# Second expert layer's normalisation scales computed during the attention phase and kept in a shared work strip

A Trainium2 kernel in raw Bass, reviewed for correctness before it was run.

## The reference

~~~python
import numpy as np
import jax
import jax.numpy as jnp
def _softmax(x, axis=-1):
    return jax.nn.softmax(x, axis=axis)
def _gelu(x):
    return jax.nn.gelu(x, approximate=True)
def _silu(x):
    return jax.nn.silu(x)
def _sigmoid(x):
    return jax.nn.sigmoid(x)
def _layernorm(x, axis=-1, eps=1e-05):
    m = jnp.mean(x, axis=axis, keepdims=True)
    v = jnp.var(x, axis=axis, keepdims=True)
    return (x - m) / jnp.sqrt(v + eps)
def _scatter_add(tgt, idx, src, axis=0):
    return tgt.at[idx].add(src)
def _segment_sum(src, seg, n):
    return jax.ops.segment_sum(src, seg, n)
kernel_name = 'mk_hybrid_d1_jaxref_r4_37da21'
def setup_inputs(seed: int=0):
    np.random.seed(seed)
    _w = jnp.asarray
    def _L0_attn_a_setup():
        import jax, jax.numpy as jnp
        import numpy as np
        HEADS = 8
        DIM_HEAD = 64
        SCALE = DIM_HEAD ** (-0.5)
        key = jax.random.key(seed)
        k1, k2, k3, k4 = jax.random.split(key, 4)
        B, N, C = (4, 4096, 256)
        x = jax.random.normal(k1, (B, N, C), dtype=jnp.float32)
        Wqkv = jax.random.normal(k2, (C, DIM_HEAD * 3), dtype=jnp.float32) * C ** (-0.5)
        Wout = jax.random.normal(k3, (DIM_HEAD, C), dtype=jnp.float32) * DIM_HEAD ** (-0.5)
        bout = jax.random.normal(k4, (C,), dtype=jnp.float32) * 0.01
        return {'x': x, 'Wqkv': Wqkv, 'Wout': Wout, 'bout': bout}
    _L0_attn_a_in = _L0_attn_a_setup()
    def _L0_attn_b_setup():
        import jax, jax.numpy as jnp
        import numpy as np
        B, T, C = (4, 512, 256)
        key = jax.random.key(seed)
        ks = jax.random.split(key, 9)
        s = 1.0 / np.sqrt(C)
        return {'x': jax.random.normal(ks[0], (B, T, C), dtype=jnp.float32), 'Wq': jax.random.uniform(ks[1], (C, C), jnp.float32, -s, s), 'bq': jax.random.uniform(ks[2], (C,), jnp.float32, -s, s), 'Wk': jax.random.uniform(ks[3], (C, C), jnp.float32, -s, s), 'bk': jax.random.uniform(ks[4], (C,), jnp.float32, -s, s), 'Wv': jax.random.uniform(ks[5], (C, C), jnp.float32, -s, s), 'bv': jax.random.uniform(ks[6], (C,), jnp.float32, -s, s), 'Wo': jax.random.uniform(ks[7], (C, C), jnp.float32, -s, s), 'bo': jax.random.uniform(ks[8], (C,), jnp.float32, -s, s)}
    _L0_attn_b_in = _L0_attn_b_setup()
    def _L0_ffn_setup():
        import jax, jax.numpy as jnp
        import numpy as np
        from jax.scipy.linalg import expm
        B, S, D, E, K, NROT = (2, 512, 256, 8, 2, 3)
        EPS = 1e-05
        def _gelu(x):
            return jax.nn.gelu(x, approximate=False)
        def _forward(x, ln_gamma, ln_beta, abel_w, abel_b, moe_gate_w, moe_gate_b, ew1, eb1, ew2, eb2, gens, gc_w, gc_b):
            residual = x
            mu = jnp.mean(x, axis=-1, keepdims=True)
            var = jnp.mean((x - mu) ** 2, axis=-1, keepdims=True)
            xn = (x - mu) * jax.lax.rsqrt(var + EPS) * ln_gamma + ln_beta
            abel_out = _gelu(xn @ abel_w + abel_b)
            logits = xn @ moe_gate_w + moe_gate_b
            topw, topi = jax.lax.top_k(logits, K)
            topw = jax.nn.softmax(topw, axis=-1)
            w_dense = jnp.sum(jax.nn.one_hot(topi, E, dtype=xn.dtype) * topw[..., None], axis=-2)
            h = _gelu(jnp.einsum('bsd,edh->ebsh', xn, ew1) + eb1[:, None, None, :])
            eo = jnp.einsum('ebsh,ehd->ebsd', h, ew2) + eb2[:, None, None, :]
            moe_out = jnp.einsum('ebsd,bse->bsd', eo, w_dense)
            for i in range(NROT):
                moe_out = moe_out @ expm(gens[i])
            combined = jnp.concatenate([abel_out, moe_out], axis=-1)
            gate = jax.nn.sigmoid(combined @ gc_w + gc_b)
            mixed = abel_out * (1.0 - gate) + moe_out * gate
            return residual + mixed
        key = jax.random.key(seed)
        ks = jax.random.split(key, 16)
        sc = 0.02
        x = jax.random.normal(ks[0], (B, S, D), jnp.float32)
        ln_gamma = 1.0 + sc * jax.random.normal(ks[1], (D,), jnp.float32)
        ln_beta = sc * jax.random.normal(ks[2], (D,), jnp.float32)
        abel_w = sc * jax.random.normal(ks[3], (D, D), jnp.float32)
        abel_b = sc * jax.random.normal(ks[4], (D,), jnp.float32)
        moe_gate_w = sc * jax.random.normal(ks[5], (D, E), jnp.float32)
        moe_gate_b = sc * jax.random.normal(ks[6], (E,), jnp.float32)
        ew1 = sc * jax.random.normal(ks[7], (E, D, 2 * D), jnp.float32)
        eb1 = sc * jax.random.normal(ks[8], (E, 2 * D), jnp.float32)
        ew2 = sc * jax.random.normal(ks[9], (E, 2 * D, D), jnp.float32)
        eb2 = sc * jax.random.normal(ks[10], (E, D), jnp.float32)
        g = sc * jax.random.normal(ks[11], (NROT, D, D), jnp.float32)
        gens = 0.5 * (g - jnp.swapaxes(g, -1, -2))
        gc_w = sc * jax.random.normal(ks[12], (2 * D, 1), jnp.float32)
        gc_b = sc * jax.random.normal(ks[13], (1,), jnp.float32)
        return dict(x=x, ln_gamma=ln_gamma, ln_beta=ln_beta, abel_w=abel_w, abel_b=abel_b, moe_gate_w=moe_gate_w, moe_gate_b=moe_gate_b, ew1=ew1, eb1=eb1, ew2=ew2, eb2=eb2, gens=gens, gc_w=gc_w, gc_b=gc_b)
    _L0_ffn_in = _L0_ffn_setup()
    _d = {'L0_attn_a_x': _L0_attn_a_in['x'], 'L0_attn_a_Wqkv': _L0_attn_a_in['Wqkv'], 'L0_attn_a_Wout': _L0_attn_a_in['Wout'], 'L0_attn_a_bout': _L0_attn_a_in['bout'], 'L0_attn_b_Wq': _L0_attn_b_in['Wq'], 'L0_attn_b_bq': _L0_attn_b_in['bq'], 'L0_attn_b_Wk': _L0_attn_b_in['Wk'], 'L0_attn_b_bk': _L0_attn_b_in['bk'], 'L0_attn_b_Wv': _L0_attn_b_in['Wv'], 'L0_attn_b_bv': _L0_attn_b_in['bv'], 'L0_attn_b_Wo': _L0_attn_b_in['Wo'], 'L0_attn_b_bo': _L0_attn_b_in['bo'], 'L0_ffn_ln_gamma': _L0_ffn_in['ln_gamma'], 'L0_ffn_ln_beta': _L0_ffn_in['ln_beta'], 'L0_ffn_abel_w': _L0_ffn_in['abel_w'], 'L0_ffn_abel_b': _L0_ffn_in['abel_b'], 'L0_ffn_moe_gate_w': _L0_ffn_in['moe_gate_w'], 'L0_ffn_moe_gate_b': _L0_ffn_in['moe_gate_b'], 'L0_ffn_ew1': _L0_ffn_in['ew1'], 'L0_ffn_eb1': _L0_ffn_in['eb1'], 'L0_ffn_ew2': _L0_ffn_in['ew2'], 'L0_ffn_eb2': _L0_ffn_in['eb2'], 'L0_ffn_gens': _L0_ffn_in['gens'], 'L0_ffn_gc_w': _L0_ffn_in['gc_w'], 'L0_ffn_gc_b': _L0_ffn_in['gc_b']}
    _x0 = _d['L0_attn_a_x']
    _d['L0_attn_a_x'] = jax.random.normal(jax.random.fold_in(jax.random.key(seed), 1), (2, 2048, 256), dtype=_x0.dtype)
    del _x0
    return _d
def reference(L0_attn_a_x, L0_attn_a_Wqkv, L0_attn_a_Wout, L0_attn_a_bout, L0_attn_b_Wq, L0_attn_b_bq, L0_attn_b_Wk, L0_attn_b_bk, L0_attn_b_Wv, L0_attn_b_bv, L0_attn_b_Wo, L0_attn_b_bo, L0_ffn_ln_gamma, L0_ffn_ln_beta, L0_ffn_abel_w, L0_ffn_abel_b, L0_ffn_moe_gate_w, L0_ffn_moe_gate_b, L0_ffn_ew1, L0_ffn_eb1, L0_ffn_ew2, L0_ffn_eb2, L0_ffn_gens, L0_ffn_gc_w, L0_ffn_gc_b):
    def _L0_attn_a_ref(x, Wqkv, Wout, bout):
        import jax, jax.numpy as jnp
        import numpy as np
        HEADS = 8
        DIM_HEAD = 64
        SCALE = DIM_HEAD ** (-0.5)
        B, N, C = x.shape
        h = HEADS
        d = DIM_HEAD // h
        qkv = x @ Wqkv
        q, k, v = jnp.split(qkv, 3, axis=-1)
        to_heads = lambda t: t.reshape(B, N, h, d).transpose(0, 2, 1, 3)
        q = to_heads(q) * SCALE
        k = jax.nn.softmax(to_heads(k), axis=-1)
        v = to_heads(v)
        context = jnp.einsum('bhnd,bhne->bhde', k, v)
        out = jnp.einsum('bhnd,bhde->bhne', q, context)
        out = out.transpose(0, 2, 1, 3).reshape(B, N, h * d)
        return out @ Wout + bout
    def _L0_attn_b_ref(x, Wq, bq, Wk, bk, Wv, bv, Wo, bo):
        import jax, jax.numpy as jnp
        import numpy as np
        B, T, C = (4, 512, 256)
        Bs, Ts, Cs = x.shape
        Q = x @ Wq.T + bq
        K = x @ Wk.T + bk
        V = x @ Wv.T + bv
        scale = 1.0 / jnp.sqrt(jnp.asarray(Cs, x.dtype))
        scores = jnp.einsum('btc,bsc->bts', Q, K) * scale
        causal = jnp.tril(jnp.ones((Ts, Ts), dtype=bool))[None]
        scores = jnp.where(causal, scores, jnp.asarray(-jnp.inf, x.dtype))
        w = jax.nn.softmax(scores, axis=-1)
        out = jnp.einsum('bts,bsc->btc', w, V)
        return out @ Wo.T + bo
    def _L0_ffn_ref(x, ln_gamma, ln_beta, abel_w, abel_b, moe_gate_w, moe_gate_b, ew1, eb1, ew2, eb2, gens, gc_w, gc_b):
        import jax, jax.numpy as jnp
        import numpy as np
        from jax.scipy.linalg import expm
        B, S, D, E, K, NROT = (2, 512, 256, 8, 2, 3)
        EPS = 1e-05
        def _gelu(x):
            return jax.nn.gelu(x, approximate=False)
        def _forward(x, ln_gamma, ln_beta, abel_w, abel_b, moe_gate_w, moe_gate_b, ew1, eb1, ew2, eb2, gens, gc_w, gc_b):
            residual = x
            mu = jnp.mean(x, axis=-1, keepdims=True)
            var = jnp.mean((x - mu) ** 2, axis=-1, keepdims=True)
            xn = (x - mu) * jax.lax.rsqrt(var + EPS) * ln_gamma + ln_beta
            abel_out = _gelu(xn @ abel_w + abel_b)
            logits = xn @ moe_gate_w + moe_gate_b
            topw, topi = jax.lax.top_k(logits, K)
            topw = jax.nn.softmax(topw, axis=-1)
            w_dense = jnp.sum(jax.nn.one_hot(topi, E, dtype=xn.dtype) * topw[..., None], axis=-2)
            h = _gelu(jnp.einsum('bsd,edh->ebsh', xn, ew1) + eb1[:, None, None, :])
            eo = jnp.einsum('ebsh,ehd->ebsd', h, ew2) + eb2[:, None, None, :]
            moe_out = jnp.einsum('ebsd,bse->bsd', eo, w_dense)
            for i in range(NROT):
                moe_out = moe_out @ expm(gens[i])
            combined = jnp.concatenate([abel_out, moe_out], axis=-1)
            gate = jax.nn.sigmoid(combined @ gc_w + gc_b)
            mixed = abel_out * (1.0 - gate) + moe_out * gate
            return residual + mixed
        return _forward(x, ln_gamma, ln_beta, abel_w, abel_b, moe_gate_w, moe_gate_b, ew1, eb1, ew2, eb2, gens, gc_w, gc_b)
    x = L0_attn_a_x
    x = x + _L0_attn_a_ref(_layernorm(x, axis=-1), L0_attn_a_Wqkv, L0_attn_a_Wout, L0_attn_a_bout)
    x = x + _L0_ffn_ref(_layernorm(x, axis=-1), L0_ffn_ln_gamma, L0_ffn_ln_beta, L0_ffn_abel_w, L0_ffn_abel_b, L0_ffn_moe_gate_w, L0_ffn_moe_gate_b, L0_ffn_ew1, L0_ffn_eb1, L0_ffn_ew2, L0_ffn_eb2, L0_ffn_gens, L0_ffn_gc_w, L0_ffn_gc_b)
    x = x + _L0_attn_b_ref(_layernorm(x, axis=-1), L0_attn_b_Wq, L0_attn_b_bq, L0_attn_b_Wk, L0_attn_b_bk, L0_attn_b_Wv, L0_attn_b_bv, L0_attn_b_Wo, L0_attn_b_bo)
    x = x + _L0_ffn_ref(_layernorm(x, axis=-1), L0_ffn_ln_gamma, L0_ffn_ln_beta, L0_ffn_abel_w, L0_ffn_abel_b, L0_ffn_moe_gate_w, L0_ffn_moe_gate_b, L0_ffn_ew1, L0_ffn_eb1, L0_ffn_ew2, L0_ffn_eb2, L0_ffn_gens, L0_ffn_gc_w, L0_ffn_gc_b)
    return x
_drawn_inputs = setup_inputs
def setup_inputs(seed=0):
    import zlib
    import numpy as np
    out = dict(_drawn_inputs(seed))
    spreads = {}
    factors = {'L0_attn_a_bout': 8.0,
     'L0_attn_b_Wq': 8.0,
     'L0_attn_b_bq': 8.0,
     'L0_attn_b_Wk': 8.0,
     'L0_attn_b_bk': 8.0,
     'L0_attn_b_Wv': 8.0,
     'L0_attn_b_bv': 8.0,
     'L0_attn_b_Wo': 8.0,
     'L0_attn_b_bo': 8.0,
     'L0_ffn_ln_gamma': 8.0,
     'L0_ffn_ln_beta': 8.0,
     'L0_ffn_abel_b': 8.0,
     'L0_ffn_moe_gate_w': 7.475,
     'L0_ffn_moe_gate_b': 8.0,
     'L0_ffn_ew1': 7.045,
     'L0_ffn_eb1': 8.0,
     'L0_ffn_ew2': 6.838,
     'L0_ffn_eb2': 8.0,
     'L0_ffn_gens': 8.0,
     'L0_ffn_gc_w': 8.0}
    for name, (base, spread) in spreads.items():
        noise = np.random.default_rng([zlib.crc32(name.encode()), seed]).standard_normal(out[name].shape)
        drawn = base * np.exp(spread * noise) if base else spread * noise
        out[name] = jnp.asarray(drawn.astype(out[name].dtype))
    for name, factor in factors.items():
        out[name] = (out[name] * factor).astype(out[name].dtype)
    return out
~~~

## The kernel before

This version passed the check below.

Parts that the change does not touch are left out, as marked.

~~~python
from contextlib import ExitStack
import concourse.bass as bass
from concourse import mybir
F32, F32R, BF16, I32 = mybir.dt.float32, mybir.dt.float32r, mybir.dt.bfloat16, mybir.dt.int32
ACT, ALU, AX = mybir.ActivationFunctionType, mybir.AluOpType, mybir.AxisListType
P = 128
EPS = 1e-5
BANK = 512
LOWEST = -3.0e38
def build(nc, d, out):
    B, N, C = d["L0_attn_a_x"].shape
    HD = d["L0_attn_a_Wout"].shape[0]
    E, _, H = d["L0_ffn_ew1"].shape
    NROT = d["L0_ffn_gens"].shape[0]
    HEADS = 8
    DH = HD // HEADS
    T = B * N
    NT = T // P
    BT = N // P
    KC = C // P
    HC = H // P
    GT = BANK // P
    NG = NT // GT
    SLOTS = 2 * T // P + E - 1
    REGION = T + P
    CW = C + 2
    WORK = 7168
    ROUTE = 669
    QROW = 32
    ctx = ExitStack()
    with ctx:
        def sb(name, shape, dt=F32):
            return ctx.enter_context(nc.sbuf_tensor(name, shape, dt))
        taken = []
        def sem(name):
            taken.append(nc.alloc_semaphore(name))
# ... lines 37 to 41 left out
        def under(name, shape, dt):
            with nc.sbuf_tensor(name, shape, dt) as t:
# ... lines 44 to 85 left out
        bank = ctx.enter_context(nc.psum_tensor("bank", [P, 8, BANK], F32))
        xg = nc.dram_tensor("slots_in", (E * REGION + P, CW), F32).ap()
        yg = nc.dram_tensor("results", (2 * T + 2 * P, CW), F32).ap()
        low1 = nc.dram_tensor("low1", (E, P, KC * H), F32).ap()
        low2 = nc.dram_tensor("low2", (E, P, HC * C), F32).ap()
        high2 = nc.dram_tensor("high2", (E, P, HC * C), F32).ap()
        xs_out = nc.dram_tensor("residual", (NG, P, GT * C), F32).ap()
        ab_out = nc.dram_tensor("dense", (NG, P, GT * C), F32).ap()
        x_in = sem("x_in")
        class Arena:
            def __init__(self, flat):
                self.flat, self.at = flat, 0
            def take(self, *shape, dt=F32, rows=P):
                n = 1
                for s in shape:
# ... lines 101 to 115 left out
        R = flat(xh)[:, 0:KC * C].rearrange("p (c j) -> p c j", c=KC)
# ... lines 117 to 120 left out
        def psum(b, n=1):
            return bank[:, b:b + n, :].rearrange("p a b -> p (a b)")
        def copy(eng, o, i, scale=1.0):
            return eng.activation(o, i, ACT.Copy, scale=scale)
        def weights():
# ... lines 126 to 128 left out
            A = a.take(NROT, KC, C)
            AT = a.take(NROT, KC, C)
            X = a.take(NROT, KC, C)
# ... lines 132 to 172 left out
            POLY = 4
# ... lines 174 to 177 left out
            with nc.Block() as block:
# ... lines 179 to 209 left out
                def _(pool):
# ... lines 211 to 221 left out
                    pool.iota(bi, pattern=[[REGION, E]], base=0, channel_multiplier=0).then_inc(iotas, 1)
                    pool.iota(ti, pattern=[[P, NT]], base=0, channel_multiplier=0).then_inc(iotas, 1)
                    pool.iota(ri, pattern=[[2 * P, NT]], base=0, channel_multiplier=2).then_inc(iotas, 1)
                    pool.iota(zi, pattern=[[0, 1]], base=2 * T, channel_multiplier=2).then_inc(iotas, 1)
                    pool.iota(ji, pattern=[[1, SLOTS]], base=0, channel_multiplier=0).then_inc(iotas, 1)
# ... lines 227 to 253 left out
                def _(v):
# ... lines 255 to 287 left out
                    for m in range(NROT):
                        v.tensor_scalar(A[:, m], gens[:, m], scale, None, ALU.mult).then_inc(A_ok, 1)
                    v.wait_ge(A_ok, NROT)
                    v.wait_ge(consts, 2)
# ... lines 292 to 295 left out
                    for q, i in enumerate((3, 2, 1, 0)):
                        for m in range(NROT):
                            v.scalar_tensor_tensor(polys[i][:, m], A[:, m], 1.0 / (3 * i + 1), eye, ALU.mult, ALU.add).then_inc(poly_ok, 1)
                        for m in range(NROT):
                            v.wait_ge(poly_ok, NROT * q + m + 1)
                            last = v.scalar_tensor_tensor(polys[i][:, m], A2[:, m], 1.0 / ((3 * i + 1) * (3 * i + 2)), polys[i][:, m],
                                                          ALU.mult, ALU.add)
                            last.then_inc(X_ok if i == 3 else b_ok, 1)
                    then(v.memset(bsel, 0.0))
                    v.wait_ge(w_small, 16 * 14)
# ... lines 306 to 336 left out
                    parts(vbp, row[:, 1, :], C, 1)
                    v.tensor_scalar(qbias[:], bank[:, 6, 0:KC], C ** -0.5, None, ALU.mult).then_inc(vb_ok, 1)
                    v.wait_ge(eb2_Y, 1)
                    then(v.tensor_copy(rem2[0:E, :], bank[0:E, 2, 0:C]))
# ... lines 341 to 465 left out
        class Norm:
            def __init__(self, name, arena):
# ... lines 468 to 473 left out
                self.var_ok, self.arg_ok, self.root_ok = sem(name + "_var"), sem(name + "_arg"), sem(name + "_root")
            def statistics(self, v, n, tiles):
                u = n % 2
                st, dif, m2, var = self.st[u], self.dif, self.m2, self.var
                for t in range(GT):
                    v.bn_stats(st[:, t, :], tiles[:, t, :]).then_inc(self.stats_ok, 1)
                v.wait_ge(self.stats_ok, GT * (n + 1))
                v.tensor_tensor(self.sum[u], st[:, :, 1], st[:, :, 4], ALU.add).then_inc(self.sums_ok, 1)
                v.tensor_tensor(dif, st[:, :, 1], st[:, :, 4], ALU.subtract).then_inc(self.sums_ok, 1)
                v.tensor_tensor(m2, st[:, :, 2], st[:, :, 5], ALU.add).then_inc(self.sums_ok, 1)
# ... lines 484 to 487 left out
                v.wait_ge(self.var_ok, 2 * n + 2)
                v.tensor_scalar(self.arg[u][:, 0, :], var, EPS, None, ALU.add).then_inc(self.arg_ok, 1)
                v.tensor_scalar(self.arg[u][:, 1, :], var, 1.0 + EPS, EPS * EPS, ALU.mult, ALU.add).then_inc(self.arg_ok, 1)
            def roots(self, pool, n):
                u = n % 2
                pool.wait_ge(self.arg_ok, 2 * (n + 1))
                pool.tensor_tensor(self.root[u].rearrange("p a t -> p (a t)"), self.arg[u].rearrange("p a t -> p (a t)"),
                                   mhalf[:], ALU.pow).then_inc(self.root_ok, 1)
        qT = work[0:HD + 1, 0:T]
        route = Arena(work[:, WORK - ROUTE:WORK])
        zab = route.take(NT)
        oh = route.take(2 * NT, E, dt=BF16).rearrange("p (k t) e -> p k t e", k=2)
        dtop, wts = route.take(NT), route.take(NT, 2)
        slot = route.take(2, NT, dt=I32)
        either = route.take(2 * SLOTS)
        prod = either[:, 0:C // 2].bitcast(BF16)
        texp, trow = (either[:, q * SLOTS:(q + 1) * SLOTS].bitcast(I32) for q in range(2))
        texpf = route.take(SLOTS)
        tails = route.take(E, dt=I32)
        def context():
            a = Arena(flat(ab))
            ln = [a.take(GT, C) for _ in range(2)]
            lnT = [a.take(KC, BANK) for _ in range(2)]
            vs = [a.take(GT, HD) for _ in range(2)]
            ks = [a.take(GT * HEADS, DH) for _ in range(2)]
            kmax, ksum = a.take(GT * HEADS), a.take(GT * HEADS)
            nb = [a.take(GT) for _ in range(2)]
            cm = [a.take(HD, rows=HD) for _ in range(B)]
            nrm = Norm("a", a)
            nb_ok, ln_ok, lnT_ps, lnT_ok = sem("a_nb"), sem("a_ln"), sem("a_lnT_ps"), sem("a_lnT")
            kvq_ps, vq_ok, kmax_ok, ksh_ok = sem("a_kvq_ps"), sem("a_vq"), sem("a_kmax"), sem("a_kshift")
            kexp_ok, ksum_ok, k_ok, ctx_ps = sem("a_kexp"), sem("a_ksum"), sem("a_k"), sem("a_ctx_ps")
            cm_ok, m_ps, ones_ok, m_ok = sem("a_cm"), sem("a_m_ps"), sem("a_ones"), sem("a_m")
            GB = NG // B
            fa = Arena(flat(xh)[:, KC * C:])
            HH = HC // 2
# ... lines 524 to 533 left out
            FY = (3, 7)
            assert 2 * E == 2 * NG
            with nc.Block() as block:
# ... lines 537 to 554 left out
                def _(pool):
                    pool.memset(work[HD:HD + 1, 0:T], 1.0).then_inc(ones_ok, 1)
                    pool.wait_ge(ones_ok, 1)
                    for g in range(NG):
                        nrm.roots(pool, g)
                @block.vector
                def _(v):
# ... lines 562 to 567 left out
                    def rest_second(n):
# ... lines 569 to 571 left out
                        v.tensor_tensor(rest2[n % 4], bank[:, FY[n % 2], :].rearrange("p (h c) -> p h c", h=HH), ew2[:, hs, e, :],
                                        ALU.subtract).then_inc(rest2_ok, 1)
                    def normalise(g):
                        u = g % 2
                        nrm.statistics(v, g, xs[:, g * GT:(g + 1) * GT, :])
                        v.wait_ge(nrm.root_ok, g + 1)
                        v.scalar_tensor_tensor(nb[u], nrm.sum[u], -0.5, nrm.root[u][:, 0, :], ALU.mult, ALU.mult
                                               ).then_inc(nb_ok, 1)
                        v.wait_ge(nb_ok, g + 1)
                        after(v, lnT_ps, g - 1)
                        for t in range(GT):
                            v.tensor_scalar(ln[u][:, t, :], xs[:, g * GT + t, :], nrm.root[u][:, 0, t:t + 1],
                                            nb[u][:, t:t + 1], ALU.mult, ALU.add).then_inc(ln_ok, 1)
                    v.wait_ge(x_in, 16 * 8)
                    normalise(0)
# ... lines 587 to 614 left out
                def _(act):
# ... lines 616 to 619 left out
                    def high_first(e, o, signal):
                        for c in range(KC):
                            act.activation(f32r(o[:, c]), ew1[:, c, e, :], ACT.Copy, scale=gam[:, c:c + 1]).then_inc(signal, 1)
                    def folded(n):
                        e, hs = half(n)
# ... lines 625 to 655 left out
                def _(pe):
# ... lines 657 to 672 left out
                    for g in range(NG + 2):
# ... lines 674 to 699 left out
                        if g >= 2:
                            h, u = g - 2, (g - 2) % 2
                            b = h // GB
                            pe.wait_ge(k_ok, h + 1)
                            pe.wait_ge(vq_ok, 2 * (h + 1))
                            for t in range(GT):
                                last = pe.matmul(bank[0:HD, 6, b * HD:(b + 1) * HD], vs[u][:, t, :],
                                                 ks[u].rearrange("p (t h) e -> p t (h e)", t=GT)[:, t, :],
                                                 start=(h % GB == 0 and t == 0), stop=(h % GB == GB - 1 and t == GT - 1), skip_group_check=True)
                            last.then_inc(ctx_ps, 1)
                        if g < NG:
                            fold(2 * g + 1)
                    for b in range(B):
                        pe.wait_ge(cm_ok, b + 1)
                        pe.matmul(bank[0:HD, b, 0:C], cm[b], wout[:], start=True, stop=True).then_inc(m_ps, 1)
        def mixture(r):
            a = Arena(work[:, T:WORK - ROUTE])
            xT = [a.take(KC, BANK) for _ in range(2)]
            nrm = Norm(f"f{r}", a)
            nb = [a.take(2, GT) for _ in range(2)]
            c1 = [a.take(GT) for _ in range(2)]
            m1, m2, i1 = (a.take(GT) for _ in range(3))
            posf = a.take(2, GT)
            i2 = posf[:, 0]
            mine = a.take(2, GT, E)
            eq, cand = mine[:, 0], mine[:, 1]
            cnt = [a.take(GT, E, dt=BF16) for _ in range(2)]
            csum = a.take(E)
            run = [a.take(E, dt=BF16) for _ in range(2)]
            pos = a.take(GT, E)
            lg = [a.take(GT, E) for _ in range(2)]
            rt = Arena(work[:, 0:T])
            ones, total = rt.take(NT), rt.take(E)
            ntile, tincl, ends = rt.take(E), rt.take(E), rt.take(E)
            cmpn, cmpt, weight = rt.take(E, NT), rt.take(SLOTS, E - 1), rt.take(SLOTS, E - 1)
            tf, row, used = rt.take(SLOTS), rt.take(SLOTS), rt.take(SLOTS)
            z, gate, shut = ([rt.take(GT) for _ in range(2)] for _ in range(3))
            zz, gw2 = ([rt.take(GT, 2) for _ in range(2)] for _ in range(2))
            RING = 4
            x = Arena(flat(xh))
            x.take(2 * 2 * (KC + HC) * P)
            xr = [x.take(CW) for _ in range(RING)]
# ... lines 742 to 765 left out
            FIRST = 2 * RING - 1
            TURNS = (SLOTS - 1 - FIRST) // RING
            TAIL = FIRST + TURNS * RING
            ranks = bank[:, 4, C + E:C + E + GT * E].rearrange("p (t e) -> p t e", t=GT)
            tiles = lambda g: slice(g * GT, (g + 1) * GT)
            def over_tiles(eng, step=None, run=None):
                run = run or (lambda tiles: [step(*t) for t in tiles])
                run([(j, j % RING, j // RING) for j in range(FIRST)])
                with eng.Fori(0, TURNS) as i:
                    run([(i * RING + k, k % RING, i + k // RING) for k in range(FIRST, FIRST + RING)])
                run([(j, j % RING, j // RING) for j in range(TAIL, SLOTS)])
            def is_last(j):
                return isinstance(j, int) and j == SLOTS - 1
            with nc.Block() as block:
                @block.vector
                def _(v):
                    n = 0
                    def then(ins):
                        nonlocal n
                        n += 1
                        ins.then_inc(dve, 1)
                        v.wait_ge(dve, n)
                    def statistics(g):
                        if r == 0:
                            v.wait_ge(att_ps, g + 1)
                            for h in range(2):
                                x2 = xs[:, g * GT + 2 * h:g * GT + 2 * h + 2, :].rearrange("p t c -> p (t c)")
                                v.tensor_tensor(x2, x2, bank[:, h, :], ALU.add).then_inc(x1_ok, 1)
                            v.wait_ge(x1_ok, 2 * (g + 1))
                        nrm.statistics(v, g, xs[:, tiles(g), :])
                    def normalise(g):
                        u = g % 2
                        v.wait_ge(nrm.root_ok, g + 1)
                        after(v, res_ok, GT * (g - 1))
                        for k in range(2):
                            v.scalar_tensor_tensor(nb[u][:, k, :], nrm.sum[u], -0.5, nrm.root[u][:, k, :], ALU.mult, ALU.mult
                                                   ).then_inc(nb_ok, 1)
                        v.tensor_scalar(c1[u], nrm.root[u][:, 0, :], 1.0, None, ALU.add).then_inc(nb_ok, 1)
                        v.wait_ge(nb_ok, 3 * (g + 1))
                        for t in range(GT):
                            v.tensor_scalar(xh[:, g * GT + t, 0:C], xs[:, g * GT + t, :], nrm.root[u][:, 1, t:t + 1],
                                            nb[u][:, 1, t:t + 1], ALU.mult, ALU.add).then_inc(xh_ok, 1)
                    eb = eidx[:].unsqueeze(1).to_broadcast([P, GT, E])
                    def best(src, m, i, onehot):
                        then(v.tensor_reduce(m, src, AX.X, ALU.max))
                        then(v.tensor_tensor(eq, src, cols(m, E), ALU.is_ge))
                        then(v.tensor_tensor(cand, eq, eb, ALU.mult))
                        then(v.tensor_reduce(i, cand, AX.X, ALU.min))
                        then(v.tensor_tensor(onehot, eb, cols(i, E), ALU.is_equal))
                    def choose(g):
                        logits = lg[g % 2]
                        oh1, oh2 = oh[:, 0, tiles(g), :], oh[:, 1, tiles(g), :]
                        v.wait_ge(lg_ok, g + 1)
                        best(logits, m1, i1, oh1)
                        v.tensor_copy(xh[:, tiles(g), C], token[:, tiles(g)]).then_inc(rows_ok, 1)
                        v.tensor_scalar(xh[:, tiles(g), C + 1], i1, float(E), None, ALU.add).then_inc(rows_ok, 1)
                        then(v.scalar_tensor_tensor(logits, oh1, LOWEST, logits, ALU.mult, ALU.add))
                        best(logits, m2, i2, oh2)
                        v.tensor_tensor(cnt[g % 2], oh1, oh2, ALU.add).then_inc(cnt_ok, 1)
                        v.tensor_tensor(dtop[:, tiles(g)], m2, m1, ALU.subtract).then_inc(d_ok, 1)
                    def locate(g):
# ... lines 827 to 831 left out
                        then(v.tensor_reduce(posf, mine, AX.X, ALU.add))
                        v.tensor_copy(slot[:, :, tiles(g)], posf).then_inc(slot_ok, 1)
                        then(v.tensor_reduce(csum, cnt[g % 2].rearrange("p t e -> p e t"), AX.X, ALU.add))
                        v.tensor_tensor(run[(g + 1) % 2], run[g % 2], csum, ALU.add).then_inc(run_ok, 1)
                        v.wait_ge(run_ok, g + 1)
                    def dense_gate(g):
                        v.wait_ge(gelu_ok, g + 1)
                        for t in range(g * GT, (g + 1) * GT):
                            after(v, zab_ok, t)
                            v.scalar_tensor_tensor(prod, ab[:, t, :], 1.0, gcw[:, 1, :], ALU.mult, ALU.mult,
                                                   accum_out=zab[:, t:t + 1]).then_inc(zab_ok, 1)
                    then(v.memset(run[0], 0.0))
                    statistics(0)
                    for g in range(NG + 2):
                        if g + 1 < NG:
                            statistics(g + 1)
                        if g < NG:
                            normalise(g)
                        if g >= 2:
                            choose(g - 2)
                            locate(g - 2)
                            dense_gate(g - 2)
                    then(v.memset(ones, 1.0))
                    v.wait_ge(zab_ok, NT)
                    v.wait_ge(tot_ps, 1)
                    then(v.tensor_copy(total, bank[:, 6, 0:E]))
                    then(v.tensor_tensor(ends, total, ebase[:], ALU.add))
                    v.tensor_copy(tails, ends).then_inc(tails_ok, 1)
                    then(v.tensor_tensor(cmpn, cols(total, NT), steps[:].unsqueeze(1).to_broadcast([P, E, NT]), ALU.is_gt))
                    then(v.tensor_reduce(ntile, cmpn, AX.X, ALU.add))
                    then(v.tensor_tensor_scan(tincl, ones[:, 0:E], ntile, 0.0, ALU.mult, ALU.add))
# ... lines 863 to 926 left out
                    for g in range(NG + 1):
                        u = g % 2
                        if g < NG:
# ... lines 930 to 938 left out
                            v.wait_ge(dve, n)
                            v.tensor_scalar(z[u], z[u], -87.0, None, ALU.max).then_inc(z_ok, 1)
                            large(g - 1, 3, True)
                            large(g - 1, 0, False)
# ... lines 943 to 953 left out
                            v.wait_ge(gate_ok, 2 * (g + 1))
                        else:
                            for dense in (True, False):
                                for t in range(GT):
                                    large(g - 1, t, dense)
                        if g >= 1:
                            v.wait_ge(xab_ok, GT * g)
                            v.wait_ge(y1_ok, GT * g)
                            xg_ = xs[:, tiles(g - 1), :]
                            v.tensor_tensor(xg_, xg_, res[(g - 1) % RING][:, :, 0, 0:C], ALU.add).then_inc(x2_ok, 1)
                @block.gpsimd
                def _(pool):
                    nrm.roots(pool, 0)
                    for g in range(NG + 2):
                        if g + 1 < NG:
                            nrm.roots(pool, g + 1)
                        if g >= 2:
                            h = g - 2
                            pool.wait_ge(rows_ok, 2 * (h + 1))
                            pool.wait_ge(slot_ok, h + 1)
                            for t in range(h * GT, (h + 1) * GT):
                                for k in range(2):
                                    pool.indirect_dma_start(out=xg, out_offset=bass.IndirectOffsetOnAxis(ap=slot[:, k, t:t + 1], axis=0),
                                                            in_=xh[:, t, :], in_offset=None).then_inc(scat, 16)
                    for j in range(SLOTS):
                        pool.wait_ge(zy_ok, j + 1)
                        pool.wait_ge(back_ok, j + 1)
                        after(pool, y_st, 16 * j)
                        pool.indirect_dma_start(out=yg, out_offset=bass.IndirectOffsetOnAxis(ap=back[j % RING], axis=0),
                                                in_=yr[j % RING], in_offset=None).then_inc(y_st, 16)
                @block.sync
                def _(sp):
                    def spill(g):
                        sp.wait_ge(res_ok, GT * (g + 1))
                        sp.dma_start(xs_out[g], xs[:, tiles(g), :].rearrange("p t c -> p (t c)")).then_inc(spilled[g % 4], 16)
                        sp.wait_ge(gelu_ok, g + 1)
                        sp.dma_start(ab_out[g], ab[:, tiles(g), :].rearrange("p t c -> p (t c)")).then_inc(spilled[g % 4], 16)
# ... lines 991 to 1010 left out
                    sp.wait_ge(padded, 16 * E)
                    sp.wait_ge(scat, 16 * 2 * NT)
                    def fetch(j, k):
                        at = sp.value_load(trow[0:1, j:j + 1] if isinstance(j, int) else trow[0:1, bass.ds(j, 1)],
# ... lines 1015 to 1030 left out
                    if r == 1:
                        o = out.rearrange("b (n p) c -> p (b n) c", p=P)
                        for g in range(NG):
                            sp.wait_ge(x2_ok, g + 1)
                            sp.dma_start(o[:, tiles(g), :], xs[:, tiles(g), :]).then_inc(o_st, 16)
                        sp.wait_ge(o_st, 16 * NG)
                @block.scalar
                def _(act):
                    for g in range(NG + 1):
                        if g < NG:
                            act.wait_ge(xT_ps, g + 1)
                            after(act, ab_ps, g - 1)
                            copy(act, xT[g % 2].rearrange("p c n -> p (c n)"), psum(2, 2)).then_inc(xT_ok, 1)
                            act.wait_ge(xh_ok, GT * (g + 1))
                            for t in range(GT):
                                act.activation(xs[:, g * GT + t, :], xs[:, g * GT + t, :], ACT.Identity, scale=c1[g % 2][:, t:t + 1],
                                               bias=nb[g % 2][:, 0, t:t + 1]).then_inc(res_ok, 1)
                        if g >= 1:
                            act.wait_ge(ab_ps, g)
                            after(act, cnt_ok, g - 2)
                            copy(act, lg[(g - 1) % 2], bank[:, 4:4 + GT, C:C + E]).then_inc(lg_ok, 1)
                            act.activation(ab[:, tiles(g - 1), :], bank[:, 4:4 + GT, 0:C], ACT.Gelu
                                           ).then_inc(gelu_ok, 1)
                    act.wait_ge(d_ok, NG)
                    act.activation(dtop, dtop, ACT.Exp).then_inc(ed_ok, 1)
                    def copy_y(j, k, turn):
                        act.wait_ge(dn_ps, j + 1)
                        after(act, y_st, 16 * (j - RING + 1))
                        copy(act, yr[k % RING][:, 0:C], bank[:, 6 + k % 2, 0:C]).then_inc(y_ok, 1)
# ... lines 1060 to 1077 left out
                    for g in range(NG + 1):
                        if g < NG:
                            act.wait_ge(z_ok, g + 1)
                            act.activation(z[g % 2], z[g % 2], ACT.Exp, scale=-1.0).then_inc(ez_ok, 1)
                        if g >= 1:
                            h = g - 1
                            act.wait_ge(gate_ok, 2 * (h + 1))
                            for t in range(GT):
                                y2 = res[h % RING][:, t, 1, 0:C]
                                act.activation(y2, y2, ACT.Copy, scale=gw2[h % 2][:, t, 1:2]).then_inc(y2_ok, 1)
                @block.tensor
                def _(pe):
                    def attend(g):
                        after(pe, x1_ok, 2 * g)
                        for t in range(GT):
                            last = pe.matmul(bank[:, t // 2, (t % 2) * C:(t % 2 + 1) * C],
                                             qT[:, (g * GT + t) * P:(g * GT + t + 1) * P], ctxm[:, g * B // NG, :],
                                             start=True, stop=True)
                        last.then_inc(att_ps, 1)
                    def dense(g):
                        pe.wait_ge(xT_ok, g + 1)
# ... lines 1099 to 1122 left out
                    for g in range(NG + 2):
                        if g < NG:
                            pe.wait_ge(xh_ok, GT * (g + 1))
                            after(pe, xT_ok, g)
                            for c in range(KC):
# ... lines 1128 to 1138 left out
                    pe.wait_ge(gelu_ok, NG)
                    pe.matmul(bank[:, 6, 0:E], onesb[:], run[NG % 2], start=True, stop=True).then_inc(tot_ps, 1)
                    pe.wait_ge(texp_ok, 1)
                    def expert(j):
# ... lines 1143 to 1176 left out
                    kept = [pe.alloc_register(f"m{r}_expert{q}") for q in range(2)]
                    def run_tiles(run):
                        if isinstance(run[0][0], int) and run[0][0] == 0:
                            e, before = expert(0), None
# ... lines 1181 to 1196 left out
                    if r == 1:
                        pe.wait_ge(high_ld, 16 * E)
                    over_tiles(pe, run=run_tiles)
                    down(SLOTS - 1, SLOTS - 1, expert(SLOTS - 1))
        def attention():
            w = Arena(work[:])
            w.take(2 * 2 * BANK)
            prob = [w.take(N) for _ in range(2)]
            pw = Arena(work[:, 2 * 2 * BANK:])
            ln = [pw.take(GT, C) for _ in range(2)]
            lnT = [pw.take(KC, BANK) for _ in range(2)]
            assert pw.at <= 2 * N
            nb = [w.take(GT) for _ in range(2)]
            nmax, rsum, rinv = w.take(BT), w.take(BT), w.take(BT)
            nrm = Norm("b", w)
            nb_ok, ln_ok, lnT_ps, lnT_ok = sem("b_nb"), sem("b_ln"), sem("b_lnT_ps"), sem("b_lnT")
            khigh_ok, klow_ok, qhigh_ok, vhigh_ok, phigh_ok = (sem("b_khigh"), sem("b_klow"), sem("b_qhigh"), sem("b_vhigh"),
                                                               sem("b_phigh"))
            qv_ps, q_ok, v_ok = sem("b_qv_ps"), sem("b_q"), sem("b_v")
            sc_ps, max_ok, exp_ok = sem("b_sc_ps"), sem("b_max"), sem("b_exp")
            pT_ps, pT_ok, pv_ok, inv_ok, x3_ok = sem("b_pT_ps"), sem("b_pT"), sem("b_pv"), sem("b_inv"), sem("b_x3")
            GB = NG // B
            chunks = [(b, i, c) for b in range(B) for i in range(BT) for c in range(i // GT + 1)]
            at = {x: n for n, x in enumerate(chunks)}
            def weighed(n):
                return at[(n - 1) // BT, (n - 1) % BT, (n - 1) % BT // GT] + 1 if n >= 1 else 0
            def blocks(i, c):
                return min(GT, i + 1 - c * GT)
            with nc.Block() as block:
                @block.gpsimd
                def _(pool):
                    for g in range(NG):
                        nrm.roots(pool, g)
                @block.vector
                def _(v):
                    def normalise(g):
                        u = g % 2
                        nrm.statistics(v, g, xs[:, g * GT:(g + 1) * GT, :])
                        v.wait_ge(nrm.root_ok, g + 1)
                        v.scalar_tensor_tensor(nb[u], nrm.sum[u], -0.5, nrm.root[u][:, 0, :], ALU.mult, ALU.mult).then_inc(nb_ok, 1)
                        v.wait_ge(nb_ok, g + 1)
                        after(v, lnT_ps, g - 1)
                        for t in range(GT):
                            v.tensor_scalar(ln[u][:, t, :], xs[:, g * GT + t, :], nrm.root[u][:, 0, t:t + 1],
                                            nb[u][:, t:t + 1], ALU.mult, ALU.add).then_inc(ln_ok, 1)
                    def low_keys(g):
                        m = slice(g % GB * BANK, (g % GB + 1) * BANK)
                        v.wait_ge(khigh_ok, g + 1)
                        v.tensor_tensor(f32r(keys[:, 1, :, m]), bank[:, 0:2, :], keys[:, 0, :, m], ALU.subtract).then_inc(klow_ok, 1)
                    def low_queries_values(g):
                        l = g % GB
                        m = slice(l * BANK, (l + 1) * BANK)
                        v.wait_ge(qhigh_ok, KC * (g + 1))
                        for c in range(KC):
                            v.scalar_tensor_tensor(f32r(queries[:, 1, c, m]), bank[:, 2 + c, :], qbias[:, c:c + 1], queries[:, 0, c, m],
                                                   ALU.add, ALU.subtract).then_inc(q_ok, 1)
                        v.wait_ge(vhigh_ok, g + 1)
                        ts = slice(l * GT, (l + 1) * GT)
                        v.tensor_tensor(f32r(values[:, 1, ts, :].rearrange("p t c -> p (t c)")), psum(4, 2),
                                        values[:, 0, ts, :].rearrange("p t c -> p (t c)"), ALU.subtract).then_inc(v_ok, 1)
                    def low_shares(n, some):
                        b, i = n // BT, n % BT
# ... lines 1259 to 1264 left out
                    for b in range(B):
# ... lines 1266 to 1275 left out
                        for i in range(BT + 1):
                            n = b * BT + i
                            if i >= 1:
                                low_shares(n - 1, slice(0, 2))
                            if i < BT:
                                v.wait_ge(sc_ps, n + 1)
                                v.tensor_reduce(nmax[:, i:i + 1], psum(0, 4)[:, 0:(i + 1) * P], AX.X, ALU.max, negate=True).then_inc(max_ok, 1)
                            if i >= 1:
                                low_shares(n - 1, slice(2, None))
                                v.wait_ge(exp_ok, n)
                                v.reciprocal(rinv[:, i - 1:i], rsum[:, i - 1:i]).then_inc(inv_ok, 1)
                                v.wait_ge(inv_ok, n)
                                v.wait_ge(pv_ok, weighed(n))
                                v.scalar_tensor_tensor(xs[:, n - 1, :], bank[:, 6 + (n - 1) % 2, 0:C], rinv[:, i - 1:i], xs[:, n - 1, :],
                                                       ALU.mult, ALU.add).then_inc(x3_ok, 1)
                @block.scalar
                def _(act):
                    for b in range(B):
                        after(act, pv_ok, weighed(b * BT))
                        for g in range(b * GB, (b + 1) * GB + 1):
                            l = g - b * GB
                            if l < GB:
                                act.wait_ge(lnT_ps, g + 1)
                                after(act, qv_ps, g - 1)
                                copy(act, lnT[g % 2], bank[:, 0:2, :]).then_inc(lnT_ok, 1)
                                copy(act, f32r(keys[:, 0, :, l * BANK:(l + 1) * BANK]), bank[:, 0:2, :]).then_inc(khigh_ok, 1)
                            if l >= 1:
                                act.wait_ge(qv_ps, g)
                                for c in range(KC):
                                    act.activation(f32r(queries[:, 0, c, (l - 1) * BANK:l * BANK]), bank[:, 2 + c, :], ACT.Identity,
                                                   bias=qbias[:, c:c + 1]).then_inc(qhigh_ok, 1)
                                copy(act, f32r(values[:, 0, (l - 1) * GT:l * GT, :].rearrange("p t c -> p (t c)")), psum(4, 2)
                                     ).then_inc(vhigh_ok, 1)
                        for i in range(BT + 1):
# ... lines 1310 to 1317 left out
                            if i < BT:
                                act.wait_ge(max_ok, n + 1)
                                after(act, pv_ok, weighed(n - 1))
                                act.activation(prob[n % 2][:, 0:(i + 1) * P], psum(0, 4)[:, 0:(i + 1) * P], ACT.Exp,
                                               bias=nmax[:, i:i + 1], accum_out=rsum[:, i:i + 1]).then_inc(exp_ok, 1)
                @block.tensor
                def _(pe):
# ... lines 1325 to 1329 left out
                    def scores(b, i):
                        n = b * BT + i
                        if i == 0:
                            pe.wait_ge(q_ok, KC * GB * (b + 1))
                            pe.wait_ge(v_ok, GB * (b + 1))
                            pe.wait_ge(klow_ok, GB * (b + 1))
                        else:
                            pe.wait_ge(exp_ok, n)
# ... lines 1338 to 1410 left out
_INS = ["L0_attn_a_x", "L0_attn_a_Wqkv", "L0_attn_a_Wout", "L0_attn_a_bout", "L0_attn_b_Wq", "L0_attn_b_bq",
# ... lines 1412 to 1415 left out
def kernel(**inputs):
# ... lines 1417 to 1422 left out
    for name in _INS:
        a = _np.ascontiguousarray(inputs[name])
        arrays[f"in_{name}_dram"] = a
        aps[name] = nc.dram_tensor(f"in_{name}_dram", a.shape, _mybir.dt.from_np(a.dtype), kind="ExternalInput").ap()
    shape = arrays["in_L0_attn_a_x_dram"].shape
    out = nc.dram_tensor("out_0_dram", shape, _mybir.dt.float32, kind="ExternalOutput").ap()
# ... lines 1429 to 1432 left out
~~~

## The change

The second `mixture` pass used to start with its own statistics, roots and scale computation for every token group. The change does that work on the vector and pool engines inside `attention()`, as soon as a group of four row tiles has its final residual. It stores four per-tile scale vectors in a reserved strip of `work` called `ahead`. `mixture(1)` then reads the strip, drops its own `Norm`, and moves `csum` and `run` into the part of `work` that is idle at that point.

~~~diff
--- before.py
+++ after.py
@@ -503,8 +503,9 @@
         prod = either[:, 0:C // 2].bitcast(BF16)
         texp, trow = (either[:, q * SLOTS:(q + 1) * SLOTS].bitcast(I32) for q in range(2))
         texpf = route.take(SLOTS)
         tails = route.take(E, dt=I32)
+        ahead = work[:, WORK - ROUTE - 4 * NT:WORK - ROUTE].rearrange("p (k t) -> p k t", k=4)
         def context():
             a = Arena(flat(ab))
             ln = [a.take(GT, C) for _ in range(2)]
             lnT = [a.take(KC, BANK) for _ in range(2)]
@@ -712,21 +713,27 @@
                     for b in range(B):
                         pe.wait_ge(cm_ok, b + 1)
                         pe.matmul(bank[0:HD, b, 0:C], cm[b], wout[:], start=True, stop=True).then_inc(m_ps, 1)
         def mixture(r):
-            a = Arena(work[:, T:WORK - ROUTE])
+            a = Arena(work[:, T:WORK - ROUTE - (4 * NT if r else 0)])
+            early = Arena(work[:, 2 * T // 3:T]) if r else a
             xT = [a.take(KC, BANK) for _ in range(2)]
-            nrm = Norm(f"f{r}", a)
-            nb = [a.take(2, GT) for _ in range(2)]
-            c1 = [a.take(GT) for _ in range(2)]
+            if r == 0:
+                nrm = Norm(f"f{r}", a)
+                nb = [a.take(2, GT) for _ in range(2)]
+                c1 = [a.take(GT) for _ in range(2)]
+            def scales(g):
+                if r:
+                    return [ahead[:, q, g * GT:(g + 1) * GT] for q in range(4)]
+                return nrm.root[g % 2][:, 1, :], nb[g % 2][:, 1, :], c1[g % 2], nb[g % 2][:, 0, :]
             m1, m2, i1 = (a.take(GT) for _ in range(3))
             posf = a.take(2, GT)
             i2 = posf[:, 0]
             mine = a.take(2, GT, E)
             eq, cand = mine[:, 0], mine[:, 1]
             cnt = [a.take(GT, E, dt=BF16) for _ in range(2)]
-            csum = a.take(E)
-            run = [a.take(E, dt=BF16) for _ in range(2)]
+            csum = early.take(E)
+            run = [early.take(E, dt=BF16) for _ in range(2)]
             pos = a.take(GT, E)
             lg = [a.take(GT, E) for _ in range(2)]
             rt = Arena(work[:, 0:T])
             ones, total = rt.take(NT), rt.take(E)
@@ -785,27 +792,30 @@
                         n += 1
                         ins.then_inc(dve, 1)
                         v.wait_ge(dve, n)
                     def statistics(g):
-                        if r == 0:
-                            v.wait_ge(att_ps, g + 1)
-                            for h in range(2):
-                                x2 = xs[:, g * GT + 2 * h:g * GT + 2 * h + 2, :].rearrange("p t c -> p (t c)")
-                                v.tensor_tensor(x2, x2, bank[:, h, :], ALU.add).then_inc(x1_ok, 1)
-                            v.wait_ge(x1_ok, 2 * (g + 1))
+                        v.wait_ge(att_ps, g + 1)
+                        for h in range(2):
+                            x2 = xs[:, g * GT + 2 * h:g * GT + 2 * h + 2, :].rearrange("p t c -> p (t c)")
+                            v.tensor_tensor(x2, x2, bank[:, h, :], ALU.add).then_inc(x1_ok, 1)
+                        v.wait_ge(x1_ok, 2 * (g + 1))
                         nrm.statistics(v, g, xs[:, tiles(g), :])
-                    def normalise(g):
+                    def make_scales(g):
                         u = g % 2
                         v.wait_ge(nrm.root_ok, g + 1)
                         after(v, res_ok, GT * (g - 1))
                         for k in range(2):
                             v.scalar_tensor_tensor(nb[u][:, k, :], nrm.sum[u], -0.5, nrm.root[u][:, k, :], ALU.mult, ALU.mult
                                                    ).then_inc(nb_ok, 1)
                         v.tensor_scalar(c1[u], nrm.root[u][:, 0, :], 1.0, None, ALU.add).then_inc(nb_ok, 1)
                         v.wait_ge(nb_ok, 3 * (g + 1))
+                    def normalise(g):
+                        if r == 0:
+                            make_scales(g)
+                        scale, offset = scales(g)[0:2]
                         for t in range(GT):
-                            v.tensor_scalar(xh[:, g * GT + t, 0:C], xs[:, g * GT + t, :], nrm.root[u][:, 1, t:t + 1],
-                                            nb[u][:, 1, t:t + 1], ALU.mult, ALU.add).then_inc(xh_ok, 1)
+                            v.tensor_scalar(xh[:, g * GT + t, 0:C], xs[:, g * GT + t, :], scale[:, t:t + 1], offset[:, t:t + 1],
+                                            ALU.mult, ALU.add).then_inc(xh_ok, 1)
                     eb = eidx[:].unsqueeze(1).to_broadcast([P, GT, E])
                     def best(src, m, i, onehot):
                         then(v.tensor_reduce(m, src, AX.X, ALU.max))
                         then(v.tensor_tensor(eq, src, cols(m, E), ALU.is_ge))
@@ -840,11 +850,12 @@
                             after(v, zab_ok, t)
                             v.scalar_tensor_tensor(prod, ab[:, t, :], 1.0, gcw[:, 1, :], ALU.mult, ALU.mult,
                                                    accum_out=zab[:, t:t + 1]).then_inc(zab_ok, 1)
                     then(v.memset(run[0], 0.0))
-                    statistics(0)
+                    if r == 0:
+                        statistics(0)
                     for g in range(NG + 2):
-                        if g + 1 < NG:
+                        if r == 0 and g + 1 < NG:
                             statistics(g + 1)
                         if g < NG:
                             normalise(g)
                         if g >= 2:
@@ -962,11 +973,12 @@
                             xg_ = xs[:, tiles(g - 1), :]
                             v.tensor_tensor(xg_, xg_, res[(g - 1) % RING][:, :, 0, 0:C], ALU.add).then_inc(x2_ok, 1)
                 @block.gpsimd
                 def _(pool):
-                    nrm.roots(pool, 0)
+                    if r == 0:
+                        nrm.roots(pool, 0)
                     for g in range(NG + 2):
-                        if g + 1 < NG:
+                        if r == 0 and g + 1 < NG:
                             nrm.roots(pool, g + 1)
                         if g >= 2:
                             h = g - 2
                             pool.wait_ge(rows_ok, 2 * (h + 1))
@@ -1041,11 +1053,12 @@
                             act.wait_ge(xT_ps, g + 1)
                             after(act, ab_ps, g - 1)
                             copy(act, xT[g % 2].rearrange("p c n -> p (c n)"), psum(2, 2)).then_inc(xT_ok, 1)
                             act.wait_ge(xh_ok, GT * (g + 1))
+                            scale, offset = scales(g)[2:4]
                             for t in range(GT):
-                                act.activation(xs[:, g * GT + t, :], xs[:, g * GT + t, :], ACT.Identity, scale=c1[g % 2][:, t:t + 1],
-                                               bias=nb[g % 2][:, 0, t:t + 1]).then_inc(res_ok, 1)
+                                act.activation(xs[:, g * GT + t, :], xs[:, g * GT + t, :], ACT.Identity, scale=scale[:, t:t + 1],
+                                               bias=offset[:, t:t + 1]).then_inc(res_ok, 1)
                         if g >= 1:
                             act.wait_ge(ab_ps, g)
                             after(act, cnt_ok, g - 2)
                             copy(act, lg[(g - 1) % 2], bank[:, 4:4 + GT, C:C + E]).then_inc(lg_ok, 1)
@@ -1209,8 +1222,9 @@
             nb = [w.take(GT) for _ in range(2)]
             nmax, rsum, rinv = w.take(BT), w.take(BT), w.take(BT)
             nrm = Norm("b", w)
             nb_ok, ln_ok, lnT_ps, lnT_ok = sem("b_nb"), sem("b_ln"), sem("b_lnT_ps"), sem("b_lnT")
+            next_ok = sem("b_next")
             khigh_ok, klow_ok, qhigh_ok, vhigh_ok, phigh_ok = (sem("b_khigh"), sem("b_klow"), sem("b_qhigh"), sem("b_vhigh"),
                                                                sem("b_phigh"))
             qv_ps, q_ok, v_ok = sem("b_qv_ps"), sem("b_q"), sem("b_v")
             sc_ps, max_ok, exp_ok = sem("b_sc_ps"), sem("b_max"), sem("b_exp")
@@ -1224,22 +1238,32 @@
                 return min(GT, i + 1 - c * GT)
             with nc.Block() as block:
                 @block.gpsimd
                 def _(pool):
-                    for g in range(NG):
-                        nrm.roots(pool, g)
+                    for n in range(2 * NG):
+                        nrm.roots(pool, n)
                 @block.vector
                 def _(v):
                     def normalise(g):
                         u = g % 2
-                        nrm.statistics(v, g, xs[:, g * GT:(g + 1) * GT, :])
-                        v.wait_ge(nrm.root_ok, g + 1)
+                        m = g + g // GB * GB
+                        nrm.statistics(v, m, xs[:, g * GT:(g + 1) * GT, :])
+                        v.wait_ge(nrm.root_ok, m + 1)
                         v.scalar_tensor_tensor(nb[u], nrm.sum[u], -0.5, nrm.root[u][:, 0, :], ALU.mult, ALU.mult).then_inc(nb_ok, 1)
                         v.wait_ge(nb_ok, g + 1)
                         after(v, lnT_ps, g - 1)
                         for t in range(GT):
                             v.tensor_scalar(ln[u][:, t, :], xs[:, g * GT + t, :], nrm.root[u][:, 0, t:t + 1],
                                             nb[u][:, t:t + 1], ALU.mult, ALU.add).then_inc(ln_ok, 1)
+                    def next_scales(g):
+                        m = g + (g // GB + 1) * GB
+                        u, ts = m % 2, slice(g * GT, (g + 1) * GT)
+                        v.wait_ge(nrm.root_ok, m + 1)
+                        for q, k in ((1, 1), (3, 0)):
+                            v.scalar_tensor_tensor(ahead[:, q, ts], nrm.sum[u], -0.5, nrm.root[u][:, k, :], ALU.mult, ALU.mult
+                                                   ).then_inc(next_ok, 1)
+                        v.tensor_copy(ahead[:, 0, ts], nrm.root[u][:, 1, :]).then_inc(next_ok, 1)
+                        v.tensor_scalar(ahead[:, 2, ts], nrm.root[u][:, 0, :], 1.0, None, ALU.add).then_inc(next_ok, 1)
                     def low_keys(g):
                         m = slice(g % GB * BANK, (g % GB + 1) * BANK)
                         v.wait_ge(khigh_ok, g + 1)
                         v.tensor_tensor(f32r(keys[:, 1, :, m]), bank[:, 0:2, :], keys[:, 0, :, m], ALU.subtract).then_inc(klow_ok, 1)
@@ -1287,8 +1311,15 @@
                                 v.wait_ge(inv_ok, n)
                                 v.wait_ge(pv_ok, weighed(n))
                                 v.scalar_tensor_tensor(xs[:, n - 1, :], bank[:, 6 + (n - 1) % 2, 0:C], rinv[:, i - 1:i], xs[:, n - 1, :],
                                                        ALU.mult, ALU.add).then_inc(x3_ok, 1)
+                                g = (n - 1) // GT
+                                if i % GT == 0:
+                                    v.wait_ge(x3_ok, n)
+                                    nrm.statistics(v, g + (g // GB + 1) * GB, xs[:, g * GT:(g + 1) * GT, :])
+                                elif i % GT == 1 and i > 1:
+                                    next_scales(g - 1)
+                        next_scales((b + 1) * GB - 1)
                 @block.scalar
                 def _(act):
                     for b in range(B):
                         after(act, pv_ok, weighed(b * BT))
~~~

## The check

The check is the build for the chip, then a run in the instruction-level simulator with its race detector on. The run must end, and the outputs must be finite and agree with the reference within bounds. The ways it can end:

A. it passes
B. a data race: two accesses to the same memory (SBUF, PSUM or DRAM) that nothing orders, a PSUM bank conflict among them
C. a semaphore race: a wait that different increments can meet, or an increment or clear that is not ordered with a wait and can change what the wait sees
D. deadlock or hang: instructions wait on each other for ever, whether the build finds the cycle, the simulator stops, or the run times out
E. NaN or inf turns up in an output or on the way
F. wrong values: finite, but they differ from the reference by more than the check allows
G. a read of memory that was never written or still holds another tile's data, or an access out of bounds
H. the build refuses the kernel: no space, an operand or instruction that the hardware rules do not allow, or a check of the builder such as low-precision accumulation
I. the chip stops the program with an error

## The review, before the run

Sizes: NT=32, GT=4, NG=8, GB=4, BT=16, SLOTS=71, WORK=7168, ROUTE=669.

**Space.**
- `ahead` is `work[:, 6371:6499]`, directly below `route`.
- In `attention()`, the arena `w` takes 2048 + 4096 + 8 + 48 words and then `Norm`. The old `mixture` arena had 2403 words and 2300 other words, so `Norm` is at most 103. `w` ends by about 6303, and the `pw` overlay ends at 6144. Neither reaches `ahead`.
- In `mixture(1)`, `a` has 6371−4096 = 2275 words. `xT` 2048, `m1/m2/i1` 12, `posf` 8, `mine` 64, `cnt` 32, `pos` 32 and `lg` 64 sum to 2260, so it fits. `csum` and `run` add 16, which would not fit, hence `early`.
- `early` starts at word 2730. The visible `rt` takes end near 1583. `qT` occupies `work[0:T]` only in pass 0, where `early` is `a`.

**Order of statistics.** `normalise` uses `m = g + g // GB * GB`, giving 0–3 and 8–11. The new calls use `g + (g // GB + 1) * GB`, giving 4–7 and 12–15. In program order this is 0..15 without gaps. The absolute waits in `statistics` therefore match, and `for n in range(2 * NG)` on pool gets its 16 `arg_ok` pairs. GB is even, so `g % 2` equals `m % 2` and `nrm.sum[u]` and `nrm.root[u]` select the right half.

**Trips.** `i % GT == 0` fires at i=4, 8, 12, 16, after row n−1 is finished. `v.wait_ge(x3_ok, n)` equals the increments made so far, in both batches (n=20 for i=4, b=1). `next_scales(g - 1)` fires at i=5, 9, 13, and the fourth call follows the loop. All eight groups fill all four rows of `ahead`, so nothing is read unwritten.

**Reuse of `arg` and `root`.**
- `statistics(m+2)` overwrites `arg[u]`, which pool reads in `roots(m)`. The `root_ok` wait for m always comes earlier on the vector engine: m=4 is waited at i=5 and m=6 is computed at i=12. Batch 1's m=8 and m=9 follow the waits for 6 and 7.
- Pool's `roots(m+2)` overwrites `root[u]`, which `next_scales(m)` reads. Nobody waits on `next_ok`, so vector program order up to the later `arg_ok` increment carries this. The passing version relied on the same order: in pass 1, `normalise(0)` read `root[0]` for `xh`, and `statistics(2)` released pool without waiting on `xh_ok`.

**Handover across blocks.** `ahead` is written in attention's block and read by vector and scalar engines in the next one. The earlier version already had a handover across the block boundary for `xs` and for `xT` over `prob`. Scalar also waits on `xh_ok` first.

**Dropped wait in pass 1.** `after(v, res_ok, GT * (g - 1))` protected the two-deep `nb` and `c1`. `ahead` has a column per tile and is not recycled. `xs` is still rewritten only after `xh_ok`. `choose` still waits on `lg_ok`, which scalar raises after the corresponding residual work.

**Deadlock.** The inserted vector work waits only on vector increments and on pool, and pool waits only on vector. No new edge involves PE or scalar.

**Semaphores.** `x3_ok` and `root_ok` each have one incrementing engine. `next_ok` is never waited on. One semaphore is added and the set belonging to `Norm("f1")` goes away.

**Values.** Rows 0..3 of `ahead` are root 1, offset 1, root 0 + 1, offset 0. `scales(g)[0:2]` and `[2:4]` pick them in that order, as the pass 0 tuple does. The arithmetic is the old arithmetic on the same final `xs`.

**Build.** `nrm`, `nb` and `c1` are unbound in pass 1, but the visible uses are guarded by `r == 0` or sit in functions not called there. The operands of `next_scales` are fp32 SBUF views with matching [P, 4] shapes.

The least trusted place is the read of `nrm.root[u]` in `next_scales` against pool's later overwrite, together with `early`, whose neighbours in `rt` are partly out of view.

Chances: A 88%, B 5%, C 1%, D 1%, E 0.5%, F 1.5%, G 1%, H 1.5%, I 0.5%.

Forecast: A

## The result

The version passed the check.

## Which parts matter

Each of these was run through the same check:

- the change without its part at lines 1234 to 1291 (from `nrm.statistics(v, g, xs[:, g * GT:(g + 1) * GT, :])`) of the kernel before: deadlocked ("DeadlockException: Deadlock detected! / simulate(): machine quiescent with 13 timeline(s) still parked — deadlock: /   core 0 I-6511: parked on SemWait { wait: SyncWait { sync_type: semaphore, id: 169, ant_name: Some("b_arg"), wait_mode: sem_ge_imm, wait_value: Some(18), wait_reg: None }, receive_overhead_ns: 35 }")

## Why

The check passed, and one run with a part left out shows what the counts rest on. The other points below rest on reading the code.

**Pool trips against vector calls.** The pool loop became `for n in range(2 * NG)`, so it makes 16 calls of `roots`. Each waits on `pool.wait_ge(self.arg_ok, 2 * (n + 1))`. Each call of `statistics` adds two to `arg_ok`, so 16 calls are needed.

Per batch, `normalise` makes four calls and the trips `i % GT == 0` make four more, at i=4, 8, 12 and 16. Over two batches that is 16.

The run without the change's part at lines 1234 to 1291 kept the longer pool loop and removed the new vector calls. In code order the pool body comes first and the vector body after it. The vector body then holds only eight `statistics` calls, which bring `arg_ok` to 16. The pool's call with n=8 waits for 18. The tool named `b_arg` with `wait_value: Some(18)`. The pool waits for an increment that no remaining instruction makes; this is not a cycle between two waits.

**Order of the statistics.** The waits inside `statistics` are absolute, such as `v.wait_ge(self.stats_ok, GT * (n + 1))`. So n must run 0 to 15 in program order.
- `m = g + g // GB * GB` gives 0–3 and 8–11.
- `g + (g // GB + 1) * GB` gives 4–7 and 12–15.

Had `normalise` kept plain g while the new calls were added, group 4 would wait for a count already passed. It could then read `st` before `bn_stats` had finished (not run).

**The two halves of `sum`, `arg` and `root`.** `next_scales` reads half `m % 2`. `normalise` still uses `g % 2`, which agrees because GB=4 is even. With an odd GB the halves would differ in the second batch (not run).

The next writer of `root[u]` is the pool's `roots(m + 2)`. It waits for `arg_ok` increments that the vector engine issues after `next_scales(m)`. For example, m=4 is read at i=5, and `statistics` for m=6 comes at i=12. No wait on `next_ok` is involved. The race detector accepted this.

**Final residual before statistics.** `v.wait_ge(x3_ok, n)` at each fourth trip asks for every residual row issued so far. In batch 1 at i=4 that is n=20. Without it, `bn_stats` would read the `xs` row just written, whose write nothing had confirmed (not run).

**Coverage and space of `ahead`.** The trips i=5, 9 and 13 and the call after the loop fill four groups per batch, so all 32 tiles have all four rows. A missing call after the loop would leave one group per batch unwritten by this pass (not run).

`ahead` is words 6371 to 6498. By the review's bound, the attention arena ends near 6303. The second `mixture` arena has 2275 words. Its visible takes sum to 2260, and `csum` with `run` would make 2276, so they moved to `early`.

**What stays open.** The one run with a part left out removed the whole vector side at once. It does not show which of the wait on `x3_ok`, the remapped m or the placement of `next_scales` is needed alone. The space bounds and the neighbours of `early` depend partly on lines left out above.

## On a chip

The Trainium skill's page "VectorE: DVE Perf Modes" reports that a VectorE read right after a VectorE write can be stale without a semaphore. `next_scales` writes `ahead` and nothing waits on `next_ok`. Between its last write and the first vector read in `mixture(1)` stands `then(v.memset(run[0], 0.0))`, a later vector instruction whose completion is waited for; the same page reports that one intervening VectorE instruction removed the stale read. The scalar engine reads `ahead` after its wait on `xh_ok`. What the block's end adds is not shown. No chip run is shown.

## The review in hindsight

The forecast was right. The deciding step was numbering the `statistics` calls: "In program order this is 0..15 without gaps", set against the pool's "16 `arg_ok` pairs". The run with the vector part left out confirms that this count is load-bearing, because the pool then parks at 18 while eight calls supply 16.

The review also closed the `arg` reuse by comparing trips (m=4 waited at i=5, m=6 computed at i=12) and counted the second `mixture` arena to the word; for the attention arena it gave an upper bound. It named the places that stayed partly out of view, such as the neighbours of `early`. No real flaw stands out.

## What to carry to other kernels

When work moves from one phase to another and shares a helper with absolute semaphore counts, number every call in program order across all batches. Then compare that total with the trip count on the other engine. Here, in the run with the vector part left out, a pool loop of 16 against eight vector calls hung at the ninth wait. Where buffers alternate between two halves, also check that the new numbering keeps the same parity and that each half is read before the call that releases its next writer.
